# A change to a kernel

A Trainium2 kernel in raw Bass. Each change is traced through the code before it is run; then its result is given, and at the end why.

## The inputs

From the reference program:

~~~python
kernel_name = 'mk_dlrm_tower_d1_rec_r8_52d903'
~~~

The reference program's inputs, by name, type and shape:

~~~text
r_dense_features: float32 [512, 128]
ids: int32 [512, 26]
tbl_0: float32 [12500, 128]
tbl_1: float32 [12500, 128]
tbl_2: float32 [1250, 128]
tbl_3: float32 [12500, 128]
tbl_4: float32 [12500, 128]
tbl_5: float32 [125000, 128]
tbl_6: float32 [1000, 128]
tbl_7: float32 [1000, 128]
tbl_8: float32 [1000, 128]
tbl_9: float32 [12500, 128]
tbl_10: float32 [12500, 128]
tbl_11: float32 [1250, 128]
tbl_12: float32 [1000, 128]
tbl_13: float32 [1000, 128]
tbl_14: float32 [12500, 128]
tbl_15: float32 [1250, 128]
tbl_16: float32 [12500, 128]
tbl_17: float32 [12500, 128]
tbl_18: float32 [1250, 128]
tbl_19: float32 [1000, 128]
tbl_20: float32 [1000, 128]
tbl_21: float32 [1000, 128]
tbl_22: float32 [1000, 128]
tbl_23: float32 [1000, 128]
tbl_24: float32 [1000, 128]
tbl_25: float32 [1000, 128]
W_top1: float32 [607, 512]
b_top1: float32 [512]
W_top2: float32 [512, 256]
b_top2: float32 [256]
W_top3: float32 [256, 1]
~~~

## The kernel

This version passes the check below.

~~~python
import concourse.bass as bass
from concourse import mybir
from contextlib import ExitStack
P = 128
NF = 26
D = 128
BATCH = 512
TILES = BATCH // P
SLOTS = NF + 1
ROWS = 32
QUADS = 4
HALF = (SLOTS - 1) // 2
Z_CHUNKS = 3
Z_RUNS = SLOTS // Z_CHUNKS
Z_ROWS = Z_RUNS * HALF
WRAP = SLOTS + HALF
H1, H2 = 512, 256
M1, M2 = H1 // P, H2 // P
PICKED = list(range(19, 26))
GATHERED = [f for f in range(NF) if f not in PICKED]
OH_TABLES = len(PICKED)
G_TABLES = len(GATHERED)
DENSE_SLOT = G_TABLES
OH_SLOT = G_TABLES + 1
VOCAB = 1000
CH = 8
VP = VOCAB // CH
DVE_CH = 6
ACT_CH = CH - DVE_CH
RING = 3
GROUPS = [(0, 4), (4, 8), (8, 12), (12, 15), (15, 18), (18, 20)]
NG = len(GROUPS)
assert GROUPS[-1][1] == OH_SLOT
def dlrm_tower(nc, dense, ids_p, ids_t, tables, w1_pairs, w1_dense, b1, w2, b2, w3, out):
    f32, f32r, i32, u32 = mybir.dt.float32, mybir.dt.float32r, mybir.dt.int32, mybir.dt.uint32
    ALU, ACT = mybir.AluOpType, mybir.ActivationFunctionType
    with ExitStack() as ctx:
        def sb(name, shape, dt=f32):
            return ctx.enter_context(nc.sbuf_tensor(name, shape, dt))
        def bank(name, cols=512):
            return ctx.enter_context(nc.psum_tensor(name, [P, cols], f32))
        def sem(name):
            return ctx.enter_context(nc.semaphore(name))
        def sems(name, n):
            return [sem(f"{name}{i}") for i in range(n)]
        ident = sb("ident", [P, P])
        row_id = sb("row_id", [P, CH])
        neg_row_id = sb("neg_row_id", [P, CH])
        ids_sb = sb("ids_sb", [P, TILES, NF], i32)
        ids_bc = sb("ids_bc", [P, RING, BATCH], i32)
        tab = sb("tab", [P, RING, CH, D])
        tab_hi = sb("tab_hi", [P, RING, CH, D], f32r)
        tab_lo = sb("tab_lo", [P, RING, CH, D], f32r)
        onehot = sb("onehot", [P, RING, CH, BATCH], f32r)
        distance = sb("distance", [P, RING, ACT_CH, BATCH])
        pickedT = sb("pickedT", [P, OH_TABLES, BATCH])
        emb = sb("emb", [P, 2, OH_SLOT, D])
        XT = sb("XT", [P, P, SLOTS])
        denseT = sb("denseT", [P, P])
        Zd = sb("Zd", [P, ROWS * (WRAP + 1)])
        pairs = sb("pairs", [P, SLOTS * HALF])
        zT = sb("zT", [P, Z_CHUNKS, P])
        w1_sb = sb("w1_sb", [P, Z_CHUNKS, H1])
        w1d_sb = sb("w1d_sb", [P, 2, H1])
        w1s_sb = sb("w1s_sb", [P, H1])
        w2_sb = sb("w2_sb", [P, M1, H2])
        w3_sb = sb("w3_sb", [P, M2])
        b1_sb = sb("b1_sb", [P, M1])
        b2_sb = sb("b2_sb", [P, M2])
        h1T = sb("h1T", [P, M1, P])
        h2T = sb("h2T", [P, M2, P])
        y_row = sb("y_row", [1, BATCH])
        bank_xt = [bank("bank_xt0"), bank("bank_xt1")]
        bank_gram = bank("bank_gram", 1024)
        bank_z = bank("bank_z")
        bank_h1 = [bank("bank_h1a"), bank("bank_h1b")]
        bank_h2 = bank("bank_h2")
        ids_loaded = sem("ids_loaded")
        ids_bc_loaded = sems("ids_bc_loaded", OH_TABLES)
        tab_loaded = sems("tab_loaded", OH_TABLES)
        w1d_loaded = sem("w1d_loaded")
        weights_loaded = sem("weights_loaded")
        dense_loaded = sems("dense_loaded", TILES)
        gathered = [sems(f"gathered{a}_", NG) for a in range(2)]
        zeroed = sem("zeroed")
        consts_ready = sem("consts_ready")
        neg_ready = sem("neg_ready")
        pad_zeroed = sem("pad_zeroed")
        picked_laid_0 = sem("picked_laid_0")
        w1s_ready = sem("w1s_ready")
        ids_spread = sem("ids_spread")
        hi_ready = sem("hi_ready")
        lo_ready = sem("lo_ready")
        dve_onehot = sem("dve_onehot")
        act_distance = sem("act_distance")
        act_onehot = sem("act_onehot")
        picked = sem("picked")
        picked_out = sem("picked_out")
        picked_laid = sem("picked_laid")
        transposed = sem("transposed")
        xt_ready = [sem("xt_ready0"), sem("xt_ready1")]
        gram_ready = sem("gram_ready")
        gram_spread = sem("gram_spread")
        pairs_ready = sem("pairs_ready")
        z_ready = sem("z_ready")
        zT_ready = sem("zT_ready")
        h1_sum = sem("h1_sum")
        h1_act = sem("h1_act")
        h1_dve = sem("h1_dve")
        h2_sum = sem("h2_sum")
        h2_act = sem("h2_act")
        h2_dve = sem("h2_dve")
        y_sum = sem("y_sum")
        y_ready = sem("y_ready")
        stored = sem("stored")
        g_dmas = [min(hi, G_TABLES) - lo for lo, hi in GROUPS]
        def wait_ring(eng, k):
            if k >= RING:
                eng.wait_ge(picked, k - RING + 1)
        block = ctx.enter_context(nc.Block())
        @block.sync
        def _(sp):
            def load_dense(t):
                sp.dma_start(emb[:, t % 2, DENSE_SLOT, :], dense[t * P:(t + 1) * P, :]).then_inc(dense_loaded[t], 16)
            def load_ids_bc(k):
                f = PICKED[k]
                sp.dma_start(ids_bc[0:VP, k % RING, :], ids_t[f:f + 1, :].to_broadcast((VP, BATCH))).then_inc(ids_bc_loaded[k], 16)
            def load_table(k):
                sp.dma_start(tab[0:VP, k % RING, :, :],
                             tables[PICKED[k]].rearrange("(p c) d -> p c d", c=CH)).then_inc(tab_loaded[k], 16)
            sp.dma_start(ids_sb[:, :, :], ids_p).then_inc(ids_loaded, 16)
            load_table(0)
            load_ids_bc(1)
            load_ids_bc(2)
            load_table(1)
            load_dense(0)
            load_table(2)
            for k in range(3, OH_TABLES):
                sp.wait_ge(act_onehot, k - RING + 1)
                sp.wait_ge(dve_onehot, 2 * (k - RING + 1))
                load_ids_bc(k)
                sp.wait_ge(lo_ready, k - RING + 1)
                load_table(k)
            load_dense(1)
            sp.wait_ge(picked, 2)
            sp.dma_start(w1d_sb[:, :, :], w1_dense.rearrange("(a p) h -> p a h", p=P)).then_inc(w1d_loaded, 16)
            sp.dma_start(w1_sb[0:Z_ROWS, :, :], w1_pairs.rearrange("(q k) h -> k q h", k=Z_ROWS)).then_inc(weights_loaded, 16)
            sp.dma_start(w2_sb[:, :, :], w2.rearrange("(k p) h -> p k h", p=P)).then_inc(weights_loaded, 16)
            sp.dma_start(b1_sb[:, :], b1).then_inc(weights_loaded, 16)
            sp.dma_start(b2_sb[:, :], b2).then_inc(weights_loaded, 16)
            sp.dma_start(w3_sb[:, :], w3).then_inc(weights_loaded, 16)
            for t in range(2, TILES):
                sp.wait_ge(transposed, (t - 1) * NG)
                load_dense(t)
            sp.wait_ge(y_ready, TILES)
            sp.dma_start(out.rearrange("b o -> o b"), y_row[:, :]).then_inc(stored, 16)
            sp.wait_ge(stored, 16)
        @block.gpsimd
        def _(pool):
            pool.iota(row_id[:, :], pattern=[[1, CH]], base=0, channel_multiplier=CH,
                      allow_small_or_imprecise_dtypes=True).then_inc(consts_ready, 1)
            pool.memset(ident[:, :], 0.0).then_inc(zeroed, 1)
            pool.wait_ge(zeroed, 1)
            pool.affine_select(out=ident[:, :], in_=ident[:, :], compare_op=ALU.not_equal, fill=1.0,
                               base=0, pattern=[[-1, P]], channel_multiplier=1).then_inc(consts_ready, 1)
            pool.wait_ge(ids_loaded, 16)
            for t in range(TILES):
                for g, (lo, hi) in enumerate(GROUPS):
                    if t >= 2:
                        pool.wait_ge(transposed, (t - 2) * NG + g + 1)
                    for slot in range(lo, min(hi, G_TABLES)):
                        f = GATHERED[slot]
                        pool.indirect_dma_start(
                            out=emb[:, t % 2, slot, :], out_offset=None, in_=tables[f][:, :],
                            in_offset=bass.IndirectOffsetOnAxis(ap=ids_sb[:, t, f:f + 1].bitcast(u32), axis=0),
                        ).then_inc(gathered[t % 2][g], 16)
        @block.tensor
        def _(pe):
            def pick_rows(k):
                if k >= 2:
                    pe.wait_ge(picked_out, k - 1)
                for n, part in enumerate((tab_hi, tab_lo)):
                    pe.wait_ge((hi_ready, lo_ready)[n], k + 1)
                    for c in range(CH):
                        if n == 0 and c == 0:
                            pe.wait_ge(dve_onehot, 2 * k + 1)
                        if n == 0 and c == DVE_CH // 2:
                            pe.wait_ge(dve_onehot, 2 * k + 2)
                        if n == 0 and c == DVE_CH:
                            pe.wait_ge(act_onehot, k + 1)
                        last = nc.tensor.matmul(bank_h1[k % 2][:, :], part[0:VP, k % RING, c, :],
                                                onehot[0:VP, k % RING, c, :],
                                                start=(n == 0 and c == 0), stop=(n == 1 and c == CH - 1))
                last.then_inc(picked, 1)
            def transpose_group(t, g):
                lo, hi = GROUPS[g]
                n = t * NG + g
                pe.wait_ge(gathered[t % 2][g], (t // 2 + 1) * 16 * g_dmas[g])
                if g == NG - 1:
                    pe.wait_ge(dense_loaded[t], 16)
                if n >= 2:
                    pe.wait_ge(xt_ready[g % 2], n // 2)
                for slot in range(lo, hi):
                    last = nc.tensor.transpose(bank_xt[g % 2][:, (slot - lo) * P:(slot - lo + 1) * P],
                                               emb[:, t % 2, slot, :], ident[:, :])
                last.then_inc(transposed, 1)
            def tile(t):
                more = t + 1 < TILES
                pe.wait_ge(xt_ready[0], (t + 1) * (NG // 2))
                pe.wait_ge(xt_ready[1], (t + 1) * (NG // 2))
                pe.wait_ge(picked_laid, t + 1)
                if t:
                    pe.wait_ge(gram_spread, t)
                else:
                    pe.wait_ge(picked_laid_0, 1)
                for i in range(P // QUADS):
                    for s in range(QUADS):
                        b = s * ROWS + i
                        last = nc.tensor.matmul(bank_gram[s * ROWS:s * ROWS + SLOTS, i * ROWS:i * ROWS + SLOTS],
                                                XT[:, b, :], XT[:, b, :], start=True, stop=True)
                last.then_inc(gram_ready, 1)
                pe.wait_ge(w1s_ready, 1)
                if t:
                    pe.wait_ge(h1_act, t)
                    pe.wait_ge(h1_dve, t)
                else:
                    pe.wait_ge(picked_out, OH_TABLES)
                sums = [bank_h1[m // 2][:, (m % 2) * P:(m % 2 + 1) * P] for m in range(M1)]
                for m in range(M1):
                    nc.tensor.matmul(sums[m], w1s_sb[:, m * P:(m + 1) * P], denseT[:, :],
                                     start=(m % 2 == 0), stop=False, skip_group_check=True)
                if more:
                    transpose_group(t + 1, 0)
                    transpose_group(t + 1, 1)
                pe.wait_ge(pairs_ready, t + 1)
                if t:
                    pe.wait_ge(h2_act, t)
                for q in range(Z_CHUNKS):
                    last = nc.tensor.transpose(bank_z[0:Z_ROWS, q * P:(q + 1) * P],
                                               pairs[:, q * Z_ROWS:(q + 1) * Z_ROWS], ident[:, :])
                last.then_inc(z_ready, 1)
                if more:
                    transpose_group(t + 1, 2)
                    transpose_group(t + 1, 3)
                pe.wait_ge(zT_ready, t + 1)
                pe.wait_ge(weights_loaded, 16 * 5)
                for m in range(M1):
                    for q in range(Z_CHUNKS):
                        last = nc.tensor.matmul(sums[m], w1_sb[0:Z_ROWS, q, m * P:(m + 1) * P], zT[0:Z_ROWS, q, :],
                                                start=False, stop=(q == Z_CHUNKS - 1), skip_group_check=True)
                    if m % 2:
                        last.then_inc(h1_sum, 1)
                if t:
                    pe.wait_ge(h2_dve, t)
                    pe.wait_ge(y_ready, t)
                for half in range(2):
                    pe.wait_ge((h1_act, h1_dve)[half], t + 1)
                    for m in range(M2):
                        for k in range(2 * half, 2 * half + 2):
                            last = nc.tensor.matmul((bank_z, bank_h2)[m][:, 0:P], w2_sb[:, k, m * P:(m + 1) * P],
                                                    h1T[:, k, :], start=(k == 0), stop=(k == M1 - 1))
                        if half:
                            last.then_inc(h2_sum, 1)
                if more:
                    transpose_group(t + 1, 4)
                    transpose_group(t + 1, 5)
                pe.wait_ge(h2_act, t + 1)
                pe.wait_ge(h2_dve, t + 1)
                for k in range(M2):
                    last = nc.tensor.matmul(bank_h2[0:1, 2 * P:3 * P], w3_sb[:, k:k + 1], h2T[:, k, :],
                                            start=(k == 0), stop=(k == M2 - 1))
                last.then_inc(y_sum, 1)
            pe.wait_ge(consts_ready, 2)
            after = {1: (0,), 2: (1,), 3: (2, 3), 4: (4, 5)}
            for k in range(OH_TABLES):
                pick_rows(k)
                for g in after.get(k, ()):
                    transpose_group(0, g)
            for t in range(TILES):
                tile(t)
        @block.vector
        def _(dve):
            def compare(k):
                dve.wait_ge(ids_spread, k + 1)
                wait_ring(dve, k)
                n = DVE_CH // 2
                ids = bank_gram[0:VP, (k % 2) * BATCH:(k % 2 + 1) * BATCH].rearrange("p (a b) -> p a b", a=1)
                for c in (0, n):
                    rows = row_id[0:VP, c:c + n].rearrange("p (c a) -> p c a", a=1)
                    nc.vector.tensor_tensor(onehot[0:VP, k % RING, c:c + n, :], ids.to_broadcast((VP, n, BATCH)),
                                            rows.to_broadcast((VP, n, BATCH)), ALU.is_equal).then_inc(dve_onehot, 1)
            def take_lo(k):
                dve.wait_ge(hi_ready, k + 1)
                nc.vector.tensor_tensor(tab_lo[0:VP, k % RING, :, :], tab[0:VP, k % RING, :, :],
                                        tab_hi[0:VP, k % RING, :, :].bitcast(f32), ALU.subtract).then_inc(lo_ready, 1)
            def lay_group(t, g):
                lo, hi = GROUPS[g]
                dve.wait_ge(transposed, t * NG + g + 1)
                nc.vector.tensor_copy(XT[:, :, lo:hi].rearrange("p b s -> p s b"),
                                      bank_xt[0][:, 0:(hi - lo) * P].rearrange("p (s b) -> p s b", b=P)
                                      ).then_inc(xt_ready[0], 1)
            def tile(t):
                more = t + 1 < TILES
                dve.wait_ge(gram_ready, t + 1)
                gram = bank_gram[:, :].rearrange("p (i c) -> p c i", c=ROWS)
                zd = Zd[:, 0:ROWS * WRAP].rearrange("p (r c) -> p c r", c=WRAP)
                nc.vector.transpose(zd[:, 0:SLOTS, :], gram[:, 0:SLOTS, :])
                nc.vector.transpose(zd[:, SLOTS:WRAP, :], gram[:, 0:HALF, :]).then_inc(gram_spread, 1)
                dve.wait_ge(gram_spread, t + 1)
                if t:
                    dve.wait_ge(z_ready, t)
                nc.vector.tensor_copy(pairs[:, :].rearrange("p (j s) -> p j s", s=HALF),
                                      Zd[:, :].rearrange("p (r c) -> p r c", c=WRAP + 1)[:, 0:SLOTS, 1:1 + HALF]
                                      ).then_inc(pairs_ready, 1)
                if more:
                    lay_group(t + 1, 0)
                    lay_group(t + 1, 2)
                dve.wait_ge(h1_sum, t * 2 + 2)
                for m in range(M1 // 2, M1):
                    last = nc.vector.tensor_scalar(h1T[:, m, :], bank_h1[1][:, (m % 2) * P:(m % 2 + 1) * P],
                                                   b1_sb[:, m:m + 1], 0.0, ALU.add, ALU.max)
                last.then_inc(h1_dve, 1)
                dve.wait_ge(h2_sum, t * 2 + 2)
                nc.vector.tensor_scalar(h2T[:, 1, :], bank_h2[:, 0:P], b2_sb[:, 1:2], 0.0,
                                        ALU.add, ALU.max).then_inc(h2_dve, 1)
                if more:
                    lay_group(t + 1, 4)
            nc.vector.memset(bank_gram[:, :], 0.0).then_inc(pad_zeroed, 1)
            dve.wait_ge(consts_ready, 1)
            after = {2: 0, 4: 2, 5: 4}
            for k in range(OH_TABLES):
                compare(k)
                take_lo(k)
                if k in after:
                    lay_group(0, after[k])
            dve.wait_ge(w1d_loaded, 16)
            nc.vector.tensor_tensor(w1s_sb[:, :], w1d_sb[:, 0, :], w1d_sb[:, 1, :], ALU.add).then_inc(w1s_ready, 1)
            dve.wait_ge(weights_loaded, 16 * 5)
            for t in range(TILES):
                tile(t)
        @block.scalar
        def _(act):
            def spread_ids(k):
                act.wait_ge(ids_bc_loaded[k], 16)
                if k >= 2:
                    act.wait_ge(dve_onehot, 2 * (k - 1))
                nc.scalar.copy(bank_gram[0:VP, (k % 2) * BATCH:(k % 2 + 1) * BATCH],
                               ids_bc[0:VP, k % RING, :]).then_inc(ids_spread, 1)
            def take_hi(k):
                act.wait_ge(tab_loaded[k], 16)
                wait_ring(act, k)
                nc.scalar.copy(tab_hi[0:VP, k % RING, :, :], tab[0:VP, k % RING, :, :]).then_inc(hi_ready, 1)
            def compare(k):
                for c in range(ACT_CH):
                    nc.scalar.activation(distance[0:VP, k % RING, c, :], ids_bc[0:VP, k % RING, :], ACT.Square,
                                         bias=neg_row_id[0:VP, DVE_CH + c:DVE_CH + c + 1]).then_inc(act_distance, 1)
                act.wait_ge(act_distance, (k + 1) * ACT_CH)
                nc.scalar.activation(onehot[0:VP, k % RING, DVE_CH:CH, :], distance[0:VP, k % RING, :, :], ACT.Relu,
                                     bias=1.0, scale=-1.0).then_inc(act_onehot, 1)
            def take_picked(k):
                act.wait_ge(picked, k + 1)
                nc.scalar.copy(pickedT[:, k, :], bank_h1[k % 2][:, :]).then_inc(picked_out, 1)
            def lay_picked(t, tables, src, done):
                if t:
                    act.wait_ge(gram_ready, t)
                nc.scalar.copy(XT[:, :, OH_SLOT + tables[0]:OH_SLOT + tables[1]].rearrange("p b s -> p s b"),
                               src).then_inc(done, 1)
            def lay_picked_tile(t):
                act.wait_ge(picked_out, OH_TABLES)
                lay_picked(t, (0, OH_TABLES), pickedT[:, :, t * P:(t + 1) * P], picked_laid)
            def lay_group(t, g):
                lo, hi = GROUPS[g]
                act.wait_ge(transposed, t * NG + g + 1)
                if g == NG - 1:
                    nc.scalar.copy(denseT[:, :], bank_xt[1][:, (DENSE_SLOT - lo) * P:(DENSE_SLOT - lo + 1) * P])
                nc.scalar.copy(XT[:, :, lo:hi].rearrange("p b s -> p s b"),
                               bank_xt[1][:, 0:(hi - lo) * P].rearrange("p (s b) -> p s b", b=P)
                               ).then_inc(xt_ready[1], 1)
            def tile(t):
                more = t + 1 < TILES
                if more:
                    lay_picked_tile(t + 1)
                    lay_group(t + 1, 1)
                act.wait_ge(z_ready, t + 1)
                nc.scalar.copy(zT[0:Z_ROWS, :, :].rearrange("p q b -> p (q b)"),
                               bank_z[0:Z_ROWS, 0:Z_CHUNKS * P]).then_inc(zT_ready, 1)
                if more:
                    lay_group(t + 1, 3)
                act.wait_ge(h1_sum, t * 2 + 1)
                for m in range(M1 // 2):
                    last = nc.scalar.activation(h1T[:, m, :], bank_h1[0][:, m * P:(m + 1) * P], ACT.Relu,
                                                bias=b1_sb[:, m:m + 1])
                last.then_inc(h1_act, 1)
                act.wait_ge(h2_sum, t * 2 + 1)
                nc.scalar.activation(h2T[:, 0, :], bank_z[:, 0:P], ACT.Relu, bias=b2_sb[:, 0:1]).then_inc(h2_act, 1)
                if more:
                    lay_group(t + 1, 5)
                act.wait_ge(y_sum, t + 1)
                nc.scalar.copy(y_row[:, t * P:(t + 1) * P], bank_h2[0:1, 2 * P:3 * P]).then_inc(y_ready, 1)
            act.dma_start(ids_bc[0:VP, 0, :], ids_t[PICKED[0]:PICKED[0] + 1, :].to_broadcast((VP, BATCH))
                          ).then_inc(ids_bc_loaded[0], 16)
            act.wait_ge(consts_ready, 1)
            nc.scalar.mul(neg_row_id[:, :], row_id[:, :], -1.0).then_inc(neg_ready, 1)
            act.wait_ge(neg_ready, 1)
            act.wait_ge(pad_zeroed, 1)
            spread_ids(0)
            after = {4: 1, 5: 3, 6: 5}
            for k in range(OH_TABLES):
                if k + 1 < OH_TABLES:
                    spread_ids(k + 1)
                take_hi(k)
                compare(k)
                if k:
                    take_picked(k - 1)
                if k in after:
                    lay_group(0, after[k])
            last = OH_TABLES - 1
            act.wait_ge(picked_out, last)
            lay_picked(0, (0, last), pickedT[:, 0:last, 0:P], picked_laid_0)
            act.wait_ge(picked, OH_TABLES)
            lay_picked(0, (last, last + 1), bank_h1[last % 2][:, 0:P].rearrange("p (s b) -> p s b", s=1), picked_laid)
            take_picked(last)
            act.wait_ge(weights_loaded, 16 * 5)
            for t in range(TILES):
                tile(t)
def pair_rows():
    feature = [1 + f for f in GATHERED] + [0] + [1 + f for f in PICKED]
    order = []
    for j in range(SLOTS):
        for step in range(1, HALF + 1):
            a, b = sorted((feature[j], feature[(j + step) % SLOTS]))
            order.append(D + a * (2 * SLOTS - a - 1) // 2 + (b - a - 1))
    return order
def kernel(**inputs):
    import numpy as np
    import concourse.bacc as bacc
    from concourse import mybir as mb
    from concourse.bass_utils import run_bass_kernel_spmd
    ids = np.asarray(inputs["ids"])
    w1 = np.asarray(inputs["W_top1"])
    n_pairs = SLOTS * HALF
    laid = {
        "dense": np.asarray(inputs["r_dense_features"]),
        "ids_p": ids.reshape(TILES, P, NF).transpose(1, 0, 2),
        "ids_t": ids.transpose(),
        "w1_pairs": w1[np.array(pair_rows())],
        "w1_dense": np.concatenate([w1[0:D], w1[D + n_pairs:]]),
        "b1": np.asarray(inputs["b_top1"]).reshape(M1, P).transpose(),
        "w2": np.asarray(inputs["W_top2"]),
        "b2": np.asarray(inputs["b_top2"]).reshape(M2, P).transpose(),
        "w3": np.asarray(inputs["W_top3"]).reshape(M2, P).transpose(),
    }
    for f in range(NF):
        laid[f"tbl_{f}"] = np.asarray(inputs[f"tbl_{f}"])
    nc = bacc.Bacc("TRN2", target_bir_lowering=False, num_devices=1)
    arrays, args = {}, {}
    for name, a in laid.items():
        a = np.ascontiguousarray(a)
        arrays[f"in_{name}"] = a
        args[name] = nc.dram_tensor(f"in_{name}", a.shape, mb.dt.from_np(a.dtype), kind="ExternalInput").ap()
    out = nc.dram_tensor("out_y", (BATCH, 1), mb.dt.float32, kind="ExternalOutput").ap()
    tables = [args.pop(f"tbl_{f}") for f in range(NF)]
    dlrm_tower(nc, tables=tables, out=out, **args)
    result = run_bass_kernel_spmd(nc, [arrays], core_ids=[0])
    return result.results[0]["out_y"]
~~~

## The check

Each version is built for the chip and then run in the instruction-level simulator with its race detector on. The run must end, and the outputs must be finite and agree with the reference within bounds. A version can fail by a data race, a semaphore race, a deadlock, NaN or inf, wrong values, a read of memory that it has not written, or a refusal by the build. The simulator fills memory that was never written with NaN and refuses most reads of bytes that still belong to an earlier tile. The race detector takes semaphore waits and drains, with what follows from them, as order. Queue order serves between TensorE's matmuls and transposes, except in the row-tile case below; on another engine it does not order a compute instruction's write after an earlier compute instruction's read, whatever the distance. It also counts as data races, when nothing orders them, two engines on one PSUM bank and 32-partition quadrant, reads included; two matmuls from different row tiles of one tiling mode into one bank and quadrant; and two Pool instructions in which different Q7 cores both read or both write the same 16 partitions, the cores being counted from each operand's start partition. A wait on an engine's compute instruction covers its earlier compute instructions. Most reads of SBUF or PSUM bytes last written under another tensor's name are refused, padding included.

## Change 1, to the kernel above

~~~diff
--- before.py
+++ after.py
@@ -204,13 +204,20 @@
                     last = nc.tensor.transpose(bank_xt[g % 2][:, (slot - lo) * P:(slot - lo + 1) * P],
                                                emb[:, t % 2, slot, :], ident[:, :])
                 last.then_inc(transposed, 1)
+            def keep_warm(n):
+                for _ in range(n):
+                    nc.tensor.transpose(bank_xt[0][:, 0:P], ident[:, :], ident[:, :])
+            def turn_pairs(t, q):
+                pe.wait_ge(pairs_ready, t * Z_CHUNKS + q + 1)
+                nc.tensor.transpose(bank_z[0:Z_ROWS, q * P:(q + 1) * P],
+                                    pairs[:, q * Z_ROWS:(q + 1) * Z_ROWS], ident[:, :]).then_inc(z_ready, 1)
             def tile(t):
                 more = t + 1 < TILES
                 pe.wait_ge(xt_ready[0], (t + 1) * (NG // 2))
                 pe.wait_ge(xt_ready[1], (t + 1) * (NG // 2))
                 pe.wait_ge(picked_laid, t + 1)
                 if t:
-                    pe.wait_ge(gram_spread, t)
+                    pe.wait_ge(gram_spread, 2 * t)
                 else:
                     pe.wait_ge(picked_laid_0, 1)
                 for i in range(P // QUADS):
@@ -232,24 +239,28 @@
                 if more:
                     transpose_group(t + 1, 0)
                     transpose_group(t + 1, 1)
-                pe.wait_ge(pairs_ready, t + 1)
+                else:
+                    keep_warm(4)
                 if t:
                     pe.wait_ge(h2_act, t)
+                turn_pairs(t, 0)
+                if more:
+                    transpose_group(t + 1, 2)
+                else:
+                    keep_warm(4)
+                turn_pairs(t, 1)
+                pe.wait_ge(weights_loaded, 16 * 5)
                 for q in range(Z_CHUNKS):
-                    last = nc.tensor.transpose(bank_z[0:Z_ROWS, q * P:(q + 1) * P],
-                                               pairs[:, q * Z_ROWS:(q + 1) * Z_ROWS], ident[:, :])
-                last.then_inc(z_ready, 1)
-                if more:
-                    transpose_group(t + 1, 2)
-                    transpose_group(t + 1, 3)
-                pe.wait_ge(zT_ready, t + 1)
-                pe.wait_ge(weights_loaded, 16 * 5)
-                for m in range(M1):
-                    for q in range(Z_CHUNKS):
+                    pe.wait_ge(zT_ready, t * Z_CHUNKS + q + 1)
+                    for m in range(M1):
                         last = nc.tensor.matmul(sums[m], w1_sb[0:Z_ROWS, q, m * P:(m + 1) * P], zT[0:Z_ROWS, q, :],
                                                 start=False, stop=(q == Z_CHUNKS - 1), skip_group_check=True)
-                    if m % 2:
-                        last.then_inc(h1_sum, 1)
+                        if q == Z_CHUNKS - 1 and m % 2:
+                            last.then_inc(h1_sum, 1)
+                    if q == 0:
+                        turn_pairs(t, 2)
+                if more:
+                    transpose_group(t + 1, 3)
                 if t:
                     pe.wait_ge(h2_dve, t)
                     pe.wait_ge(y_ready, t)
@@ -264,9 +275,8 @@
                 if more:
                     transpose_group(t + 1, 4)
                     transpose_group(t + 1, 5)
-                pe.wait_ge(h2_act, t + 1)
-                pe.wait_ge(h2_dve, t + 1)
                 for k in range(M2):
+                    pe.wait_ge((h2_act, h2_dve)[k], t + 1)
                     last = nc.tensor.matmul(bank_h2[0:1, 2 * P:3 * P], w3_sb[:, k:k + 1], h2T[:, k, :],
                                             start=(k == 0), stop=(k == M2 - 1))
                 last.then_inc(y_sum, 1)
@@ -304,14 +314,17 @@
                 dve.wait_ge(gram_ready, t + 1)
                 gram = bank_gram[:, :].rearrange("p (i c) -> p c i", c=ROWS)
                 zd = Zd[:, 0:ROWS * WRAP].rearrange("p (r c) -> p c r", c=WRAP)
-                nc.vector.transpose(zd[:, 0:SLOTS, :], gram[:, 0:SLOTS, :])
-                nc.vector.transpose(zd[:, SLOTS:WRAP, :], gram[:, 0:HALF, :]).then_inc(gram_spread, 1)
-                dve.wait_ge(gram_spread, t + 1)
-                if t:
-                    dve.wait_ge(z_ready, t)
-                nc.vector.tensor_copy(pairs[:, :].rearrange("p (j s) -> p j s", s=HALF),
-                                      Zd[:, :].rearrange("p (r c) -> p r c", c=WRAP + 1)[:, 0:SLOTS, 1:1 + HALF]
-                                      ).then_inc(pairs_ready, 1)
+                nc.vector.transpose(zd[:, 0:SLOTS, :], gram[:, 0:SLOTS, :]).then_inc(gram_spread, 1)
+                for q in range(Z_CHUNKS):
+                    dve.wait_ge(gram_spread, 2 * t + min(q, 1) + 1)
+                    if t:
+                        dve.wait_ge(z_ready, (t - 1) * Z_CHUNKS + q + 1)
+                    runs = slice(q * Z_RUNS, (q + 1) * Z_RUNS)
+                    nc.vector.tensor_copy(pairs[:, :].rearrange("p (j s) -> p j s", s=HALF)[:, runs, :],
+                                          Zd[:, :].rearrange("p (r c) -> p r c", c=WRAP + 1)[:, runs, 1:1 + HALF]
+                                          ).then_inc(pairs_ready, 1)
+                    if q == 0:
+                        nc.vector.transpose(zd[:, SLOTS:WRAP, :], gram[:, 0:HALF, :]).then_inc(gram_spread, 1)
                 if more:
                     lay_group(t + 1, 0)
                     lay_group(t + 1, 2)
@@ -380,10 +393,11 @@
                 more = t + 1 < TILES
                 if more:
                     lay_picked_tile(t + 1)
-                    lay_group(t + 1, 1)
-                act.wait_ge(z_ready, t + 1)
-                nc.scalar.copy(zT[0:Z_ROWS, :, :].rearrange("p q b -> p (q b)"),
-                               bank_z[0:Z_ROWS, 0:Z_CHUNKS * P]).then_inc(zT_ready, 1)
+                for q in range(Z_CHUNKS):
+                    act.wait_ge(z_ready, t * Z_CHUNKS + q + 1)
+                    nc.scalar.copy(zT[0:Z_ROWS, q, :], bank_z[0:Z_ROWS, q * P:(q + 1) * P]).then_inc(zT_ready, 1)
+                    if more and q == 1:
+                        lay_group(t + 1, 1)
                 if more:
                     lay_group(t + 1, 3)
                 act.wait_ge(h1_sum, t * 2 + 1)
~~~

### Trace

1. The diff, hunk by hunk.
- Hunk 1 (TensorE): adds `keep_warm`, transposes of `ident` into `bank_xt[0][:, 0:P]` with no semaphore. Adds `turn_pairs(t, q)`, one transpose into `bank_z` columns `q*128..`, waiting on `pairs_ready` and incrementing `z_ready` per chunk. The gram wait becomes `gram_spread >= 2*t`.
- Hunk 2 (TensorE): the order becomes `turn_pairs(t,0)`, group 2, `turn_pairs(t,1)`, then matmuls with q outer and a `zT_ready` wait per chunk. `turn_pairs(t,2)` follows the q=0 matmuls, group 3 comes after the loop, and `h1_sum` is incremented at q=2.
- Hunk 3 (TensorE): the `h2_act` and `h2_dve` waits move into the k loop of the last matmul, which writes `bank_h2`.
- Hunk 4 (VectorE): each transpose into `Zd` increments `gram_spread`. The `pairs` copy is split into three chunks of 9 runs, and the wrap transpose follows chunk 0.
- Hunk 5 (ScalarE): the `bank_z` to `zT` copy is split into three, and `lay_group(t+1, 1)` moves to after q=1.

2. The geometry of `bank_z`. It is `[128, 512]` fp32, 2048 bytes per partition, which is one bank. `Z_ROWS` = 9 × 13 = 117, so each chunk covers partitions 0..116, all four quadrants. Chunk q holds bytes 512q..512q+511 of the same bank. The Trainium skill's page "PSUM — Partial Sum Buffer" states that a TensorE write and a ScalarE read on one bank and quadrant collide even when they touch disjoint columns. The check counts such a pair as a data race.

3. Tile 0 on `bank_z`, by hand.
- TensorE `turn_pairs(0,0)`: `pe.wait_ge(pairs_ready, 1)`, writes columns 0..127, `z_ready` becomes 1.
- ScalarE q=0: `act.wait_ge(z_ready, 1)`, reads `bank_z[0:117, 0:128]`, `zT_ready` becomes 1.
- TensorE `transpose_group(1, 2)`: n = 8. It waits for `gathered[1][2]` and `xt_ready[0] >= 4`.
- TensorE `turn_pairs(0,1)`: `pe.wait_ge(pairs_ready, 2)`, writes columns 128..255.

Does any wait before `turn_pairs(0,1)` place it after ScalarE's read of chunk 0? The fourth increment of `xt_ready[0]` is VectorE's `lay_group(1, 0)`. Before it, VectorE has waited on `gram_ready`, `gram_spread` and `transposed >= 7`. Those come from its own instructions and from TensorE instructions ahead of `turn_pairs(0,0)`. `pairs_ready` is also VectorE's. The gathers are Pool DMAs with no wait at t < 2. The first TensorE wait on ScalarE's copy is `pe.wait_ge(zT_ready, 1)`, which stands in the q loop after `turn_pairs(0,1)`. In the other direction, ScalarE's read waits only for `z_ready >= 1`, not 2. The write of chunk 1 and the read of chunk 0 share a bank and quadrants, and no wait orders them.

4. The third chunk. `turn_pairs(0,2)` follows `zT_ready >= 1`, so it is ordered after the read of chunk 0. ScalarE's read of chunk 1 waits for `z_ready >= 2` and produces `zT_ready` = 2. TensorE waits for that value only at q=1, after `turn_pairs(0,2)`. This is a second unordered pair of the same kind. For t=1 and t=2 the counts shift by 3 and both pairs recur. At t=3 `keep_warm(4)` replaces group 2 and carries no wait, so both pairs remain there too.

5. Could a hang come first? Tile 0 up to the pair in step 3:
- TensorE's gram gives `gram_ready` = 1.
- VectorE's first transpose gives `gram_spread` = 1, chunk 0 is copied, and the second transpose gives 2.
- Chunks 1 and 2 wait for `min(q,1)+1` = 2, which is met, so `pairs_ready` reaches 3.
- `lay_group(1,0)` needs `transposed >= 7`. That comes from group (1,0), whose own wait `xt_ready[0] >= 3` was met at the start of the tile.

Then VectorE's `lay_group(1,2)` needs `transposed >= 9`, supplied by group 2. Group 3 has n = 9 and needs `xt_ready[1] >= 4`. That is ScalarE's `lay_group(1,1)`, which follows the q=1 copy and needs `transposed >= 8`. ScalarE's `lay_group(1,3)` needs `transposed >= 10`, and group 3 is issued before TensorE's wait on `h1_act`. At t=1 VectorE waits for `z_ready` 1, 2 and 3, all given in tile 0. Every wait has its increment upstream, so no cycle forms.

6. Does chunk 0 read wrap columns before the second transpose writes them? `Zd` has 32 × 41 elements. Run j reads flat index 41j + 1 + s, which in the 40-wide view is row j, column j + 1 + s.
- Chunk 0: j ≤ 8 and s ≤ 12, highest column 21, below 27. The first transpose suffices.
- Chunk 1: j = 17 reaches column 30 and needs the wrap. It waits for `2*t + 2`.
- Chunk 2: j = 26 reaches column 39, inside `WRAP` = 40.

The second transpose writes columns 27..39, which chunk 0 does not read. The elements are disjoint.

7. `Zd` across tiles. The first transpose of tile t+1 overwrites what the copies of tile t read. It waits for `gram_ready >= t+2`. That gram follows `turn_pairs(t,2)` on TensorE, which waited for `pairs_ready >= 3t+3`. The chain closes it. `pe.wait_ge(gram_spread, 2*t)` covers both reads of `bank_gram` by tile t−1, at values 2, 4 and 6.

8. `pairs` and `zT` reuse. The chunk q copy at tile t waits for `z_ready >= 3(t-1)+q+1`, which is exactly the transpose that read that chunk in the tile before. ScalarE's write of `zT` chunk q follows `z_ready` of tile t, whose transpose is later on TensorE than tile t−1's matmuls on `zT`.

9. Accumulation in `bank_h1`. The `start=(m % 2 == 0)` matmuls are unchanged. With q outer, each `sums[m]` still receives three matmuls with `start=False`. `h1_sum` is incremented at q=2 for m=1 and m=3, twice per tile, matching the waits `t*2+1` and `t*2+2`. After m=1 only `bank_h1[1]` is written, so ScalarE's read of `bank_h1[0]` meets no later write in that tile.

10. `keep_warm` at t=3. It writes `bank_xt[0]`, whose reader is VectorE. The tile opens with `xt_ready[0] >= 12`, the last of its 12 increments, so all reads are done. `ident` is written before `consts_ready` reaches 2, which TensorE waits for. The operands are SBUF in and fp32 PSUM out, 128 × 128, legal for TensorE.

11. Hunk 3 removes the `h2_dve` wait ahead of k=0. That matmul writes `bank_h2[0:1, 256:384]`, quadrant 0, after `h2_act >= t+1` only. ScalarE's activation behind that count waited for `h2_sum >= 2t+1`. VectorE reads `bank_h2[:, 0:P]` after `h2_sum >= 2t+2`. For t < 3, group 4 waits on `xt_ready[0]` from `lay_group(t+1, 2)`, which precedes that read, and group 5 waits on ScalarE. Nothing places the k=0 write after VectorE's read of the same bank and quadrant. This is a third conflict, met later in tile 0.

12. Weighing. The build has no new space or illegal operand to refuse, the waits form no cycle, and the indices are right. Three unordered PSUM pairs remain on every schedule. The first met is `turn_pairs(0,1)` writing `bank_z` against ScalarE's read of chunk 0. Next is `turn_pairs(0,2)` against the read of chunk 1, and then the k=0 write into `bank_h2`. The forecast is a data race, a bank conflict on `bank_z` in tile 0.

Verdict before the run: it fails with a data race (chance of passing: 3 in 100).

### Result

The version failed with a data race.

~~~text
PsumBankConflict: PSUM bank conflict (core 0): Activation READ(bank_z) and the earlier PE WRITE(bank_z) both use PSUM bank 4, partitions 0-31, and nothing orders them: the earlier instruction is PE instruction #278 and engine Activation is only synchronized with PE instructions through #273.
Prior Instruction I-688 :  PE Matmult wait:S[pairs_ready]>=2 out=[dt.float32@bank_z_set+128:[[512, 117], [1, 128]]] in=[dt.float32@ident_set:[[128, 128], [1, 128]], dt.float32@pairs_set+117:[[351, 128], [1, 117]]] start_tensor_calc=True stop_tensor_calc=True is_transpose=True tile_size=(128, 128) tile_position=(0, 0)  update:S[z_ready]++1
Current Instruction I-1581 : ACT TensorCopy wait:S[z_ready]>=1 out=[dt.float32@zT_set:[[384, 117], [1, 128]]] in=[dt.float32@bank_z_set:[[512, 117], [1, 128]]]  update:S[zT_ready]++1
~~~

## Trying a fix

Step 3 found this pair: PE #278 is `turn_pairs(0, 1)` (`pairs_ready` >= 2, `bank_z` +128), while Activation's chunk 0 read waits for `z_ready` >= 1, covering PE only through #273. Steps 4 and 11 name the siblings. Conflicting accesses need separate banks or quadrants, or waits; alternation preserves chunk overlap.

~~~diff
--- before.py
+++ after.py
@@ -210,5 +210,5 @@
             def turn_pairs(t, q):
                 pe.wait_ge(pairs_ready, t * Z_CHUNKS + q + 1)
-                nc.tensor.transpose(bank_z[0:Z_ROWS, q * P:(q + 1) * P],
+                nc.tensor.transpose((bank_z, bank_h2)[q % 2][0:Z_ROWS, q * P:(q + 1) * P],
                                     pairs[:, q * Z_ROWS:(q + 1) * Z_ROWS], ident[:, :]).then_inc(z_ready, 1)
             def tile(t):
@@ -243,5 +243,5 @@
                     keep_warm(4)
                 if t:
-                    pe.wait_ge(h2_act, t)
+                    pe.wait_ge(y_ready, t)
                 turn_pairs(t, 0)
                 if more:
@@ -278,5 +278,5 @@
                 for k in range(M2):
                     pe.wait_ge((h2_act, h2_dve)[k], t + 1)
-                    last = nc.tensor.matmul(bank_h2[0:1, 2 * P:3 * P], w3_sb[:, k:k + 1], h2T[:, k, :],
+                    last = nc.tensor.matmul(bank_z[0:1, 2 * P:3 * P], w3_sb[:, k:k + 1], h2T[:, k, :],
                                             start=(k == 0), stop=(k == M2 - 1))
                 last.then_inc(y_sum, 1)
@@ -396,5 +396,6 @@
                 for q in range(Z_CHUNKS):
                     act.wait_ge(z_ready, t * Z_CHUNKS + q + 1)
-                    nc.scalar.copy(zT[0:Z_ROWS, q, :], bank_z[0:Z_ROWS, q * P:(q + 1) * P]).then_inc(zT_ready, 1)
+                    nc.scalar.copy(zT[0:Z_ROWS, q, :],
+                                   (bank_z, bank_h2)[q % 2][0:Z_ROWS, q * P:(q + 1) * P]).then_inc(zT_ready, 1)
                     if more and q == 1:
                         lay_group(t + 1, 1)
@@ -411,5 +412,5 @@
                     lay_group(t + 1, 5)
                 act.wait_ge(y_sum, t + 1)
-                nc.scalar.copy(y_row[:, t * P:(t + 1) * P], bank_h2[0:1, 2 * P:3 * P]).then_inc(y_ready, 1)
+                nc.scalar.copy(y_row[:, t * P:(t + 1) * P], bank_z[0:1, 2 * P:3 * P]).then_inc(y_ready, 1)
             act.dma_start(ids_bc[0:VP, 0, :], ids_t[PICKED[0]:PICKED[0] + 1, :].to_broadcast((VP, BATCH))
                           ).then_inc(ids_bc_loaded[0], 16)
~~~

Chunk 1 now uses `bank_h2`; chunk 2 returns to `bank_z` only after `zT_ready` counts chunk 0's read. The last product uses `bank_z`, whose activation read `h2_act` covers, so VectorE's `bank_h2` read no longer meets k=0. The new risk is reuse across tiles: `y_ready` guards `bank_z`, and the previous k=1 wait on `h2_dve` guards `bank_h2`. No bank is added and no wait cycle appears, so a pass is likely. Chance of passing: 91 in 100.

The patched version passed the check.

The run confirms that the build accepts the patch, that the waits still end and that the check finds no race or wrong value; no chip ran it. It cures the fault: the chunk copies keep their overlap through two banks. What it gives up: `turn_pairs(t, 0)` now waits for the previous tile's `y_ready`, where it waited for `h2_act`. No run tested moving the last product to `bank_z` alone; by the code, that move removes the conflict of step 11, which the other hunks leave in place.

## Why change 1 failed

The rule is the check's: two engines on one PSUM bank and quadrant need an order, reads included, and disjoint columns do not supply one. The Trainium skill's page "PSUM — Partial Sum Buffer" agrees and reports `PSUM_COLLISION` and wrong reads, so a chip could raise that error and return wrong data to ScalarE when the two overlap in time (no chip ran it). Before the change, the single `z_ready` increment on the last of three transposes kept ScalarE's read behind all the writes.

The trace in hindsight. The forecast was right. Step 3 decided it, resting on the bank geometry of step 2, and both hold. The result settles that the build accepts the version and that the run met no hang or other fault before this pair. It does not show the conflicts of steps 4 and 11, since the message names one pair; both follow from the code. The patched version removes all three together, so its pass does not test them one by one. No step rested on left-out lines or a guess.

To carry over. When one PSUM evacuation is split into chunks so that TensorE writes the next chunk while ScalarE or VectorE reads the previous one, check whether the chunks share a bank and quadrant. If they do, the later write and the earlier chunk's read need an order, by waits that put either one first, or else separate banks or quadrants, because disjoint columns do not separate them.
